# Scheduling of the transposed bias columns and their scaled copy in the Scalar engine's setup, two-layer gated cross-attention kernel

A Trainium2 kernel in raw Bass, reviewed for correctness before it was run.

## The reference

~~~python
import numpy as np
import jax
import jax.numpy as jnp
def _softmax(x, axis=-1):
    return jax.nn.softmax(x, axis=axis)
def _gelu(x):
    return jax.nn.gelu(x, approximate=True)
def _silu(x):
    return jax.nn.silu(x)
def _sigmoid(x):
    return jax.nn.sigmoid(x)
def _layernorm(x, axis=-1, eps=1e-05):
    m = jnp.mean(x, axis=axis, keepdims=True)
    v = jnp.var(x, axis=axis, keepdims=True)
    return (x - m) / jnp.sqrt(v + eps)
def _scatter_add(tgt, idx, src, axis=0):
    return tgt.at[idx].add(src)
def _segment_sum(src, seg, n):
    return jax.ops.segment_sum(src, seg, n)
kernel_name = 'mk_flamingo_gated_d2_seqx_r4_975273'
def setup_inputs(seed: int=0):
    np.random.seed(seed)
    _w = jnp.asarray
    def _rec_inputs():
        import jax
        import jax.numpy as jnp
        _rk = jax.random.key(seed)
        x = -0.0003929 + 0.9999 * jax.random.normal(jax.random.fold_in(_rk, 1), (2, 1024, 256), jnp.float32)
        _lenS = 1024 - jax.random.randint(jax.random.fold_in(_rk, 7), (2,), 0, max(1, 1024 // 4) + 1, jnp.int32)
        _lenS2 = 77 - jax.random.randint(jax.random.fold_in(_rk, 8), (2,), 0, max(1, 77 // 4) + 1, jnp.int32)
        _ctx_512P = jax.random.normal(jax.random.fold_in(_rk, 11), (2, 16, 128), jnp.float32)
        _ctx_512c = jax.random.dirichlet(jax.random.fold_in(_rk, 511), 0.3 * jnp.ones((16,), jnp.float32), (2, 77))
        _ctx_512t = jnp.einsum('bsk,bkd->bsd', _ctx_512c, _ctx_512P)
        _ctx_512t = _ctx_512t * jax.lax.rsqrt(jnp.mean(jnp.square(_ctx_512t)) + 1e-12) * 0.953939
        ctx_512 = 4.13588e-05 + 0.999923 * (_ctx_512t + 0.3 * jax.random.normal(jax.random.fold_in(_rk, 611), (2, 77, 128), jnp.float32))
        _g = jax.random.normal(jax.random.fold_in(_rk, 9001), (2, 2), jnp.float32)
        _g = jnp.sign(_g) * jnp.maximum(jnp.abs(_g), 1.0) + (_g == 0) * 1.0
        g_xattn = _g[0]
        g_ffn = _g[1]
        return (x, ctx_512, g_xattn, g_ffn)
    x, ctx_512, g_xattn, g_ffn = _rec_inputs()
    def _L0_xattn_setup():
        import jax, jax.numpy as jnp
        import numpy as np
        B, LQ, LK = (8, 512, 512)
        QD, KD, VD = (256, 128, 128)
        key = jax.random.key(seed)
        ks = jax.random.split(key, 9)
        s = 0.02
        return {'query': jax.random.normal(ks[0], (B, LQ, QD), jnp.float32), 'key': jax.random.normal(ks[1], (B, LK, KD), jnp.float32), 'value': jax.random.normal(ks[2], (B, LK, VD), jnp.float32), 'Wq': jax.random.normal(ks[3], (QD, QD), jnp.float32) * s, 'bq': jnp.zeros((QD,), jnp.float32), 'Wk': jax.random.normal(ks[4], (KD, QD), jnp.float32) * s, 'bk': jnp.zeros((QD,), jnp.float32), 'Wv': jax.random.normal(ks[5], (VD, QD), jnp.float32) * s, 'bv': jnp.zeros((QD,), jnp.float32)}
    _L0_xattn_all = _L0_xattn_setup()
    _L0_xattn_in = {k: v for k, v in _L0_xattn_all.items() if k in ('Wq', 'bq', 'Wk', 'bk', 'Wv', 'bv')}
    del _L0_xattn_all
    def _L0_ffn_setup():
        import jax, jax.numpy as jnp
        import numpy as np
        MANT_BITS = 8
        _PWL_X = jnp.linspace(-4.0, 4.0, 33, dtype=jnp.float32)
        _PWL_Y = 0.5 * _PWL_X * (1.0 + jax.lax.erf(_PWL_X / jnp.sqrt(jnp.float32(2.0))))
        def float2fix(x, mantissa_bits):
            s = jnp.float32(2.0 ** mantissa_bits)
            q = jnp.round(x * s) / s
            return x + jax.lax.stop_gradient(q - x)
        def pwlin_gelu_basic(x, mantissa_bits_in, mantissa_bits_out):
            xq = float2fix(x, mantissa_bits_in)
            y = jnp.interp(xq, _PWL_X, _PWL_Y)
            y = jnp.where(xq > 4.0, xq, jnp.where(xq < -4.0, jnp.float32(0.0), y))
            return float2fix(y, mantissa_bits_out)
        key = jax.random.key(seed)
        k_x, k_w1, k_b1, k_w2, k_b2 = jax.random.split(key, 5)
        dim, ff_dim = (256, 1024)
        B, S = (32, 128)
        sc1 = 1.0 / np.sqrt(dim)
        sc2 = 1.0 / np.sqrt(ff_dim)
        return {'x': jax.random.normal(k_x, (B, S, dim), dtype=jnp.float32), 'w1': jax.random.uniform(k_w1, (dim, ff_dim), jnp.float32, -sc1, sc1), 'b1': jax.random.uniform(k_b1, (ff_dim,), jnp.float32, -sc1, sc1), 'w2': jax.random.uniform(k_w2, (ff_dim, dim), jnp.float32, -sc2, sc2), 'b2': jax.random.uniform(k_b2, (dim,), jnp.float32, -sc2, sc2)}
    _L0_ffn_all = _L0_ffn_setup()
    _L0_ffn_in = {k: v for k, v in _L0_ffn_all.items() if k in ('w1', 'b1', 'w2', 'b2')}
    del _L0_ffn_all
    def _L1_xattn_setup():
        import jax, jax.numpy as jnp
        import numpy as np
        HEADS = 16
        D_MODEL = 256
        IMG_MODEL = 128
        D_K = D_MODEL // HEADS
        key = jax.random.key(seed)
        ks = jax.random.split(key, 12)
        B, LQ, LKV = (8, 512, 256)
        s_dm = 1.0 / np.sqrt(D_MODEL)
        s_im = 1.0 / np.sqrt(IMG_MODEL)
        return {'q': jax.random.normal(ks[0], (B, LQ, D_MODEL), jnp.float32), 'k': jax.random.normal(ks[1], (B, LKV, IMG_MODEL), jnp.float32), 'v': jax.random.normal(ks[2], (B, LKV, IMG_MODEL), jnp.float32), 'Wq': jax.random.normal(ks[3], (D_MODEL, D_MODEL), jnp.float32) * s_dm, 'bq': jnp.zeros((D_MODEL,), jnp.float32), 'Wk': jax.random.normal(ks[4], (IMG_MODEL, D_MODEL), jnp.float32) * s_im, 'bk': jnp.zeros((D_MODEL,), jnp.float32), 'Wv': jax.random.normal(ks[5], (IMG_MODEL, D_MODEL), jnp.float32) * s_im, 'bv': jnp.zeros((D_MODEL,), jnp.float32), 'Wo': jax.random.normal(ks[6], (D_MODEL, D_MODEL), jnp.float32) * s_dm, 'bo': jnp.zeros((D_MODEL,), jnp.float32)}
    _L1_xattn_all = _L1_xattn_setup()
    _L1_xattn_in = {k: v for k, v in _L1_xattn_all.items() if k in ('Wq', 'bq', 'Wk', 'bk', 'Wv', 'bv', 'Wo', 'bo')}
    del _L1_xattn_all
    def _L1_ffn_setup():
        import math
        import jax, jax.numpy as jnp
        import numpy as np
        K = 2
        CAP_FACTOR = 1.0
        EPS = 1e-09
        key = jax.random.key(seed)
        ks = jax.random.split(key, 6)
        B, S, D, H, E = (4, 512, 256, 1024, 8)
        x = jax.random.normal(ks[0], (B, S, D), jnp.float32)
        wg = jax.random.normal(ks[1], (D, E), jnp.float32) * 0.02
        w1 = jax.random.normal(ks[2], (E, D, H), jnp.float32) * 0.02
        b1 = jnp.zeros((E, H), jnp.float32)
        w2 = jax.random.normal(ks[3], (E, H, D), jnp.float32) * 0.02
        b2 = jnp.zeros((E, D), jnp.float32)
        return {'x': x, 'wg': wg, 'w1': w1, 'b1': b1, 'w2': w2, 'b2': b2}
    _L1_ffn_all = _L1_ffn_setup()
    _L1_ffn_in = {k: v for k, v in _L1_ffn_all.items() if k in ('wg', 'w1', 'b1', 'w2', 'b2')}
    del _L1_ffn_all
    return {'x': x, 'ctx_512': ctx_512, 'g_xattn': g_xattn, 'g_ffn': g_ffn, 'L0_xattn_Wq': _L0_xattn_in['Wq'], 'L0_xattn_bq': _L0_xattn_in['bq'], 'L0_xattn_Wk': _L0_xattn_in['Wk'], 'L0_xattn_bk': _L0_xattn_in['bk'], 'L0_xattn_Wv': _L0_xattn_in['Wv'], 'L0_xattn_bv': _L0_xattn_in['bv'], 'L0_ffn_w1': _L0_ffn_in['w1'], 'L0_ffn_b1': _L0_ffn_in['b1'], 'L0_ffn_w2': _L0_ffn_in['w2'], 'L0_ffn_b2': _L0_ffn_in['b2'], 'L1_xattn_Wq': _L1_xattn_in['Wq'], 'L1_xattn_bq': _L1_xattn_in['bq'], 'L1_xattn_Wk': _L1_xattn_in['Wk'], 'L1_xattn_bk': _L1_xattn_in['bk'], 'L1_xattn_Wv': _L1_xattn_in['Wv'], 'L1_xattn_bv': _L1_xattn_in['bv'], 'L1_xattn_Wo': _L1_xattn_in['Wo'], 'L1_xattn_bo': _L1_xattn_in['bo'], 'L1_ffn_wg': _L1_ffn_in['wg'], 'L1_ffn_w1': _L1_ffn_in['w1'], 'L1_ffn_b1': _L1_ffn_in['b1'], 'L1_ffn_w2': _L1_ffn_in['w2'], 'L1_ffn_b2': _L1_ffn_in['b2']}
def reference(x, ctx_512, g_xattn, g_ffn, L0_xattn_Wq, L0_xattn_bq, L0_xattn_Wk, L0_xattn_bk, L0_xattn_Wv, L0_xattn_bv, L0_ffn_w1, L0_ffn_b1, L0_ffn_w2, L0_ffn_b2, L1_xattn_Wq, L1_xattn_bq, L1_xattn_Wk, L1_xattn_bk, L1_xattn_Wv, L1_xattn_bv, L1_xattn_Wo, L1_xattn_bo, L1_ffn_wg, L1_ffn_w1, L1_ffn_b1, L1_ffn_w2, L1_ffn_b2):
    import jax
    import jax.numpy as jnp
    def _L0_xattn_ref(query, key, value, Wq, bq, Wk, bk, Wv, bv):
        import jax, jax.numpy as jnp
        import numpy as np
        B, LQ, LK = (8, 512, 512)
        QD, KD, VD = (256, 128, 128)
        q = jnp.einsum('bld,de->ble', query, Wq) + bq
        k = jnp.einsum('bld,de->ble', key, Wk) + bk
        v = jnp.einsum('bld,de->ble', value, Wv) + bv
        scores = jnp.einsum('bqe,bke->bqk', q, k)
        attn = jax.nn.softmax(scores, axis=-1)
        out = jnp.einsum('bqk,bke->bqe', attn, v)
        return out
    def _L0_ffn_ref(x, w1, b1, w2, b2):
        import jax, jax.numpy as jnp
        import numpy as np
        MANT_BITS = 8
        _PWL_X = jnp.linspace(-4.0, 4.0, 33, dtype=jnp.float32)
        _PWL_Y = 0.5 * _PWL_X * (1.0 + jax.lax.erf(_PWL_X / jnp.sqrt(jnp.float32(2.0))))
        def float2fix(x, mantissa_bits):
            s = jnp.float32(2.0 ** mantissa_bits)
            q = jnp.round(x * s) / s
            return x + jax.lax.stop_gradient(q - x)
        def pwlin_gelu_basic(x, mantissa_bits_in, mantissa_bits_out):
            xq = float2fix(x, mantissa_bits_in)
            y = jnp.interp(xq, _PWL_X, _PWL_Y)
            y = jnp.where(xq > 4.0, xq, jnp.where(xq < -4.0, jnp.float32(0.0), y))
            return float2fix(y, mantissa_bits_out)
        h = jnp.einsum('bsd,df->bsf', x, w1) + b1
        h = float2fix(h, MANT_BITS)
        h = pwlin_gelu_basic(h, MANT_BITS, MANT_BITS)
        h = float2fix(h, MANT_BITS)
        out = jnp.einsum('bsf,fd->bsd', h, w2) + b2
        return float2fix(out, MANT_BITS)
    def _L1_xattn_ref(q, k, v, Wq, bq, Wk, bk, Wv, bv, Wo, bo):
        import jax, jax.numpy as jnp
        import numpy as np
        HEADS = 16
        D_MODEL = 256
        IMG_MODEL = 128
        D_K = D_MODEL // HEADS
        B, LQ, _ = q.shape
        LKV = k.shape[1]
        qh = (q @ Wq + bq).reshape(B, LQ, HEADS, D_K).transpose(0, 2, 1, 3)
        kh = (k @ Wk + bk).reshape(B, LKV, HEADS, D_K).transpose(0, 2, 1, 3)
        vh = (v @ Wv + bv).reshape(B, LKV, HEADS, D_K).transpose(0, 2, 1, 3)
        scale = 1.0 / np.sqrt(D_K)
        scores = jnp.einsum('bhqd,bhkd->bhqk', qh, kh) * scale
        attn = jax.nn.softmax(scores, axis=-1)
        out = jnp.einsum('bhqk,bhkd->bhqd', attn, vh)
        concat = out.transpose(0, 2, 1, 3).reshape(B, LQ, D_MODEL)
        return concat @ Wo + bo
    def _L1_ffn_ref(x, wg, w1, b1, w2, b2):
        import math
        import jax, jax.numpy as jnp
        import numpy as np
        K = 2
        CAP_FACTOR = 1.0
        EPS = 1e-09
        B, S, D = x.shape
        E = wg.shape[1]
        xt = x.reshape(-1, D)
        N = xt.shape[0]
        cap = int(math.ceil(CAP_FACTOR * K * N / E))
        logits = xt.astype(jnp.float32) @ wg.astype(jnp.float32)
        scores = jax.nn.softmax(logits, axis=-1)
        gvals, gidx = jax.lax.top_k(scores, K)
        gvals = gvals / jnp.clip(gvals.sum(-1, keepdims=True), EPS)
        offset = jnp.zeros((E,), jnp.int32)
        pos_l, keep_l = ([], [])
        for kk in range(K):
            m = jax.nn.one_hot(gidx[:, kk], E, dtype=jnp.int32)
            loc = jnp.cumsum(m, axis=0) - 1 + offset[None, :]
            offset = offset + m.sum(axis=0)
            pos = jnp.take_along_axis(loc, gidx[:, kk:kk + 1], axis=1)[:, 0]
            keep = pos < cap
            pos_l.append(jnp.where(keep, pos, 0))
            keep_l.append(keep)
        pos = jnp.stack(pos_l, axis=1)
        keep = jnp.stack(keep_l, axis=1)
        gvals = gvals * keep
        e_flat = gidx.reshape(-1)
        p_flat = pos.reshape(-1)
        kmask = keep.reshape(-1).astype(x.dtype)
        x_rep = jnp.repeat(xt, K, axis=0)
        disp = jnp.zeros((E, cap, D), x.dtype).at[e_flat, p_flat].add(x_rep * kmask[:, None])
        h = jax.nn.gelu(jnp.einsum('ecd,edh->ech', disp, w1) + b1[:, None, :], approximate=False)
        y = jnp.einsum('ech,ehd->ecd', h, w2) + b2[:, None, :]
        yk = y[e_flat, p_flat]
        w = gvals.reshape(-1).astype(x.dtype)
        out = (yk * w[:, None]).reshape(N, K, D).sum(axis=1)
        return out.reshape(B, S, D)
    x = x + jnp.tanh(g_xattn[0]) * _L0_xattn_ref(_layernorm(x, axis=-1), ctx_512, ctx_512, L0_xattn_Wq, L0_xattn_bq, L0_xattn_Wk, L0_xattn_bk, L0_xattn_Wv, L0_xattn_bv)
    x = x + jnp.tanh(g_ffn[0]) * _L0_ffn_ref(_layernorm(x, axis=-1), L0_ffn_w1, L0_ffn_b1, L0_ffn_w2, L0_ffn_b2)
    x = x + jnp.tanh(g_xattn[1]) * _L1_xattn_ref(_layernorm(x, axis=-1), ctx_512, ctx_512, L1_xattn_Wq, L1_xattn_bq, L1_xattn_Wk, L1_xattn_bk, L1_xattn_Wv, L1_xattn_bv, L1_xattn_Wo, L1_xattn_bo)
    x = x + jnp.tanh(g_ffn[1]) * _L1_ffn_ref(_layernorm(x, axis=-1), L1_ffn_wg, L1_ffn_w1, L1_ffn_b1, L1_ffn_w2, L1_ffn_b2)
    return x
_drawn_inputs = setup_inputs
def setup_inputs(seed=0):
    import zlib
    import numpy as np
    out = dict(_drawn_inputs(seed))
    spreads = {'g_ffn': (-1.0, 0.6),
     'L0_xattn_bq': (0.0, 0.369),
     'L0_xattn_bk': (0.0, 0.8),
     'L0_xattn_bv': (0.0, 0.1),
     'L1_xattn_bq': (0.0, 0.325),
     'L1_xattn_bk': (0.0, 0.8),
     'L1_xattn_bv': (0.0, 0.1),
     'L1_xattn_bo': (0.0, 0.1),
     'L1_ffn_b1': (0.0, 0.477),
     'L1_ffn_b2': (0.0, 0.1)}
    factors = {'L0_ffn_b1': 5.125, 'L0_ffn_b2': 4.05}
    for name, (base, spread) in spreads.items():
        noise = np.random.default_rng([zlib.crc32(name.encode()), seed]).standard_normal(out[name].shape)
        drawn = base * np.exp(spread * noise) if base else spread * noise
        out[name] = jnp.asarray(drawn.astype(out[name].dtype))
    for name, factor in factors.items():
        out[name] = (out[name] * factor).astype(out[name].dtype)
    return out
~~~

## The kernel before

This version read memory that it had not written, or went out of bounds:

~~~text
RuntimeError: Attempt to read data for sbuf tensor biasT (id: 26) accessed memory that's uninitialized
~~~

Parts that the change does not touch are left out, as marked.

~~~python
from contextlib import ExitStack
import concourse.bass as bass
from concourse import mybir
F32 = mybir.dt.float32
F32R = mybir.dt.float32r
BF16 = mybir.dt.bfloat16
I32 = mybir.dt.int32
U32 = mybir.dt.uint32
I16 = mybir.dt.int16
U16 = mybir.dt.uint16
ALU = mybir.AluOpType
ACT = mybir.ActivationFunctionType
AX_X = mybir.AxisListType.X
P = 128
GRID0 = 1.5 * 2.0 ** 23
STEP = 0.25
HALF_SHIFT = 10
LN_EPS = 1e-5
GATE_EPS = 1e-9
ORDER = [0, 1, 2, 3, 5, 6, 7, 8, 4, 9]
ROUNDS = ([(0, c) for c in range(4)] + [(1, c) for c in range(4)]
          + [(2, 0), (2, 1), (2, 2), (3, 0), (2, 3), (3, 1), (3, 2), (3, 3), (3, 4)])
PIECES = [(0, 4), (4, 4), (8, 4), (12, 2), (14, 2)]
APPLY_AT, COLUMNS_AT, TOP_AT = {7: 0, 11: 1, 15: 2}, {1: 0, 4: 1, 8: 2, 12: 3}, {7: 0, 11: 1, 13: 2, 16: 3}
HIGH_AT = [1, 3, 5, 7, 9, 11, 13, 14]
LAG, LAG_B = 3, 4
def bcast(ap, shape):
    return ap.to_broadcast(shape)
def flamingo_gated_two_layers(nc, x, ctx_512, g_xattn, g_ffn,
                              Wq0, bq0, Wk0, bk0, Wv0, bv0, w1_0, b1_0, w2_0, b2_0,
                              Wq1, bq1, Wk1, bk1, Wv1, bv1, Wo1, bo1, wg, w1, b1, w2, b2, out):
    B, S, D = x.shape
    KEYS, CD = ctx_512.shape[1:]
    FF = w1_0.shape[1]
    NE = wg.shape[1]
    TOK = B * S
    NT = TOK // P
    NC = NT // 4
    KD = D // P
    PAIRS = FF // (2 * P)
    HEADS, HD = 16, D // 16
    HH = HEADS // KD
    HK = HH * KEYS
    KP = KEYS + 1
    KJ = -(-HK // P)
    CAP = 2 * TOK // NE
    SLOT_TILES = NE * CAP // P
    NB_PAIRS = NC * PAIRS
    RING = 2 * PAIRS
    BLOCKS = [(0, 0, 2), (0, 2, 2)] + [(e, 0, 4) for e in range(1, NE - 1)] + [(NE - 1, 0, 2), (NE - 1, 2, 2)]
    INPUTS = [(0, 0, 2), (0, 2, 2)] + [(e, 0, 4) for e in range(1, NE)]
    NG = len(BLOCKS) * PAIRS
    NS = 8
# ... lines 54 to 57 left out
    normed_rows = nc.dram_tensor("normed_rows", [TOK, D], F32).ap()
    normed_tiles = normed_rows.rearrange("(t p) d -> p t d", p=P)
    with ExitStack() as ctx:
        def sb(name, shape, dt=F32):
            return ctx.enter_context(nc.sbuf_tensor(name, shape, dt))
        def sem(name):
            return ctx.enter_context(nc.semaphore(name))
# ... lines 65 to 84 left out
        NBR = 4 + 8 + 8 * NE + 8
        biasT = sb("biasT", [P, NBR])
        ident = sb("ident", [P, P])
        tri = sb("tri", [P, P], BF16)
# ... lines 89 to 102 left out
        bo_unit = sb("bo_unit", [P, KD])
        b1_units = sb("b1_units", [P, 2 * PAIRS])
        spread = sb("spread", [P, 4])
        slot_gate = sb("slot_gate", [P, SLOT_TILES])
        src_idx = sb("src_idx", [P, SLOT_TILES], I32)
        dst_idx = sb("dst_idx", [P, SLOT_TILES], I32)
        PS = ctx.enter_context(nc.psum_tensor("PS", [P, 8, 512], F32))
        BK0, BQ0, B1_0, B1 = 0, 2, 4, 12
        BQ1, BK1, BV1, BO1 = [B1 + 8 * NE + 2 * i for i in range(4)]
        def view(a, *shape):
# ... lines 113 to 149 left out
        KW = take(1, KD, 2, KEYS)
# ... lines 151 to 217 left out
        T = PS[:, 0:2, :]
        H = PS[:, 2:6, :].rearrange("p (s f) n -> p s f n", s=2)
        O = PS[:, 6:8, :].rearrange("p b (t d) -> p (b t) d", d=D)
        SA_pad = [PS[:, 2 + 2 * i, 0:4 * KP].rearrange("p (t n) -> p t n", t=4) for i in range(2)]
        SA = [s[:, :, 0:KEYS] for s in SA_pad]
        ATA = [PS[:, 3 + 2 * i, :] for i in range(2)]
        TQ = PS[:, 0, :]
        SC = PS[:, 1:5, :]
# ... lines 226 to 228 left out
        LG = TQ[:, 0:4 * NE].rearrange("p (t e) -> p t e", t=4)
# ... lines 230 to 283 left out
        shift_ready = sem("shift_ready")
        units_ready = sem("units_ready")
        knot_ready = sem("knot_ready")
        gelu_ready = sem("gelu_ready")
# ... lines 288 to 344 left out
        NR = len(ROUNDS)
# ... lines 346 to 387 left out
        INPUT_AT = [None, 1] + [PAIRS * (e + 1) - 2 for e in range(1, NE)]
# ... lines 389 to 394 left out
        PLACES = [(j, h) for j in range(KJ) for h in range(HH) if KEYS * h < min(P * (j + 1), HK) and KEYS * (h + 1) > P * j]
        @block.sync
        def _(sp):
# ... lines 398 to 414 left out
            later(wk1_sb, Wk1)
            later(bias_rows[B1_0 - 4:B1_0 + 4, :], rows(b1_0))
            later(bias_rows[B1 - 4:B1 - 4 + 8 * NE, :], b1.rearrange("e (r p) -> (e r) p", p=P))
            for at_row, src in ((BQ1, bq1), (BK1, bk1), (BV1, bv1), (BO1, bo1)):
# ... lines 419 to 464 left out
            load_unit(2 * PAIRS + 2)
            save(1)
            load_unit(2 * PAIRS + 3)
            save(2)
            sp.wait_ge(c_scores, NT)
            sp.dma_start(b2e_bc, b2.rearrange("e d -> (e d)").partition_broadcast(P)
                         .rearrange("p (e d) -> p e d", e=NE)).then_inc(b2e_loaded, 16)
            save(3)
            save(4)
            for u in range(3 * PAIRS, (NE + 1) * PAIRS):
                load_unit(u)
        @block.gpsimd
        def _(pool):
            def link(ins, n=[0]):
                n[0] += 1
                ins.then_inc(pool_chain, 1)
                pool.wait_ge(pool_chain, n[0])
            pool.memset(minus_half[:, :], -0.5).then_inc(consts_made, 1)
            link(pool.memset(ident[:, :], 0.0))
            pool.affine_select(out=ident[:, :], in_=ident[:, :], compare_op=ALU.not_equal, fill=1.0,
                               base=0, pattern=[[-1, P]], channel_multiplier=1).then_inc(consts_made, 1)
            link(pool.memset(ones_row[:, :], 1.0))
            link(pool.memset(headmask, 1.0))
            link(pool.affine_select(out=headmask, in_=headmask, compare_op=ALU.is_ge, fill=0.0,
                                    base=0, pattern=[[-HD, HH]], channel_multiplier=1))
            pool.affine_select(out=headmask, in_=headmask, compare_op=ALU.is_ge, fill=0.0,
                               base=HD - 1, pattern=[[HD, HH]], channel_multiplier=-1).then_inc(consts_made, 1)
            link(pool.memset(rowmask, 1.0))
            link(pool.affine_select(out=rowmask, in_=rowmask, compare_op=ALU.is_ge, fill=0.0,
                                    base=0, pattern=[[P, KJ], [-KEYS, HH]], channel_multiplier=1))
            pool.affine_select(out=rowmask, in_=rowmask, compare_op=ALU.is_ge, fill=0.0,
                               base=KEYS - 1, pattern=[[-P, KJ], [KEYS, HH]],
                               channel_multiplier=-1).then_inc(consts_made, 1)
            pool.memset(ones_bf[:, :], 1.0).then_inc(consts_made, 1)
            link(pool.memset(tri[:, :], 0.0))
            pool.affine_select(out=tri[:, :], in_=tri[:, :], compare_op=ALU.is_ge, fill=-1.0,
                               base=-1, pattern=[[1, P]], channel_multiplier=-1).then_inc(consts_made, 1)
            link(pool.memset(tri_up[:, :], 0.0))
            pool.affine_select(out=tri_up[:, :], in_=tri_up[:, :], compare_op=ALU.is_ge, fill=1.0,
                               base=-1, pattern=[[1, P]], channel_multiplier=-1).then_inc(consts_made, 1)
            pool.wait_ge(consts_made, 7)
            def power(r):
                pool.wait_ge(var_ready, r + 1)
                n = tiles_of(r)[1]
                pool.tensor_tensor(rstd[:, r % NS, 0:n], ve[:, r % NS, 0:n], minus_half[:, 0:n],
                                   ALU.pow).then_inc(rstd_ready, 1)
            def low_parts(u, a=0, b=2):
                if a == 0:
                    pool.wait_ge(w_hi_ready, u + 1)
                ins = pool.tensor_tensor(w_lo[:, u % RING, a:b, :, :].rearrange("p a b c -> p (a b c)"),
                                         w_raw[:, u % 2, a:b, :, :].rearrange("p a b c -> p (a b c)"),
                                         w_hi[:, u % RING, a:b, :, :].rearrange("p a b c -> p (a b c)").bitcast(F32),
                                         ALU.subtract)
                if b == 2:
                    ins.then_inc(w_lo_ready, 1)
            power(0)
            power(1)
            pool.wait_ge(xn_ready, 2)
            pool.memset(Vblk[:, :, :, 0:P], 0.0).then_inc(vblk_zeroed, 1)
            power(2)
            for c in range(1, NC):
                pool.wait_ge(a_scores, c + 1)
                low_parts(c - 1, 0, 1)
                power(c + 2)
                low_parts(c - 1, 1, 2)
            pool.wait_ge(knot_ready, 1)
            low_parts(NC - 1)
            power(NC + 2)
            power(NC + 3)
            power(2 * NC)
            pool.wait_ge(hT_used, NB_PAIRS)
            flag = dict(allow_small_or_imprecise_dtypes=True)
            pool.iota(iota_e, pattern=[[1, NE]], base=0, channel_multiplier=0, **flag).then_inc(rt_consts, 1)
            pool.iota(tile_of, pattern=[[0, 2], [1, NT]], base=0, channel_multiplier=0, **flag).then_inc(rt_consts, 1)
            pool.iota(places, pattern=[[1, P], [0, 2]], base=0, channel_multiplier=0, **flag).then_inc(rt_consts, 1)
            pool.iota(part1, pattern=[[1, 1]], base=1, channel_multiplier=1, **flag).then_inc(rt_consts, 1)
            link(pool.memset(notfirst, 1.0))
            pool.memset(notfirst[:, :, 0:1], 0.0).then_inc(rt_consts, 1)
            def low_beside(i, t):
                pool.wait_ge(c_max, KD * t + 1)
                low_parts(PAIRS + i)
            power(round_of(2, 1))
            low_beside(0, 2)
            low_beside(1, 4)
            power(round_of(2, 2))
            low_beside(2, 6)
            power(round_of(3, 0))
            low_beside(3, 8)
            power(round_of(2, 3))
            low_beside(4, 10)
            power(round_of(3, 1))
            low_beside(5, 12)
            low_beside(6, 14)
            power(round_of(3, 2))
            low_beside(7, 15)
            power(round_of(3, 3))
            power(round_of(3, 4))
            def gather(i):
                if i == 0:
                    pool.wait_ge(idx_ready, 1)
                    for r in (NR, NR + 1):
                        pool.wait_ge(xn_saved[r % 2], 16 * saves_before(r))
                pool.wait_ge(tr_ready, turns_to(NR + i - 2))
                e, first, count = INPUTS[i]
                for j in range(count):
                    a = 4 * e + first + j
                    pool.indirect_dma_start(xn[:, (NR + i) % 2, j, :], None, normed_rows,
                                            bass.IndirectOffsetOnAxis(ap=src_idx[:, a:a + 1].bitcast(U32), axis=0),
                                            bounds_check=TOK - 1, oob_is_err=False).then_inc(gathered[i % 2][j], 16)
            def scatter(e):
                if e == 0:
                    pool.wait_ge(out_init, 16 * len(PIECES))
                else:
                    pool.wait_ge(added, 64 * e)
                for j in range(4):
                    a = 4 * e + j
                    pool.wait_ge(y_ready, a + 1)
                    pool.indirect_dma_start(out_rows,
                                            bass.IndirectOffsetOnAxis(ap=dst_idx[:, a:a + 1].bitcast(U32), axis=0),
                                            yD[:, e % 2, j, :], None, bounds_check=TOK - 1, oob_is_err=False,
                                            compute_op=ALU.add).then_inc(added, 16)
            for i in range(3):
                gather(i)
            for e in range(NE):
                if e + 3 < len(INPUTS):
                    gather(e + 3)
                scatter(e)
            pool.wait_ge(added, 64 * NE)
        @block.scalar
        def _(act):
            def link(ins, n=[0]):
                n[0] += 1
                ins.then_inc(act_chain, 1)
                act.wait_ge(act_chain, n[0])
            def x_hi(r):
                act.wait_ge(tr_ready, turns_to(r))
                if r >= 2:
                    round_used(act, r - 2)
                n = P * tiles_of(r)[1]
                act.activation(xT_hi[:, r % 2, :, 0:n], T[:, :, 0:n], ACT.Copy).then_inc(xhi_ready, 1)
            def x_hi_half(r, half):
                act.wait_ge(tr_ready, turns_to(r) - 1 + half)
                if half == 0:
                    round_used(act, r - 2)
                turned, columns = half_turned(half)
                act.activation(xT_hi[:, r % 2, :, columns], turned, ACT.Copy).then_inc(xhi_ready, 1)
            def x_rest(r):
                act.wait_ge(rest_ready, r - NC)
                act.activation(xT_lo[:, r % 2, :, :], T, ACT.Copy).then_inc(xlo_ready, 1)
            def x_copy(r):
                act.wait_ge(tr_ready, r + 1)
                if r >= 2:
                    round_used(act, r - 2)
                act.activation((xT_even, xT_odd)[r % 2], T, ACT.Copy).then_inc(xlo_ready, 1)
            def high_parts(u):
                act.wait_ge(raw_loaded[u % 2], 32 * (u // 2 + 1))
                if u == RING - 1:
                    act.wait_ge(a_scores, NC)
                if u >= RING:
                    v = u - RING
                    act.wait_ge(hT_used, NB_PAIRS if v < PAIRS else NB_PAIRS + v + 1)
                act.activation(w_hi[:, u % RING, :, :, :].rearrange("p a b c -> p (a b c)"),
                               w_raw[:, u % 2, :, :, :].rearrange("p a b c -> p (a b c)"),
                               ACT.Copy).then_inc(w_hi_ready, 1)
            act.dma_start(ctx_sb[0:KEYS, :, :], ctx_512.rearrange("b k d -> k b d")).then_inc(ctx_loaded, 16)
            act.dma_start(wk0_sb, Wk0).then_inc(ctx_loaded, 16)
            for at_row, src in ((BK0, bk0), (BQ0, bq0)):
                act.dma_start(bias_rows0[at_row:at_row + 2, :], src.rearrange("(r p) -> r p", p=P)).then_inc(b0_loaded, 16)
            act.wait_ge(setup_psum, 1)
            act.activation(ctxT, PS[:, 2, 0:2 * KEYS].rearrange("p (b k) -> p b k", b=2), ACT.Copy).then_inc(ctx_copied, 1)
            act.wait_ge(setup_psum, 2)
            act.activation(biasT[:, 0:4], PS[:, 4, 320:324], ACT.Copy).then_inc(ctx_copied, 1)
            act.wait_ge(ctx_copied, 2)
            for m in range(KD):
                ins = act.activation(KT0[:, m, :], PS[:, 4, m * 2 * KEYS:(m + 1) * 2 * KEYS], ACT.Identity,
                                     bias=biasT[:, BK0 + m:BK0 + m + 1])
            ins.then_inc(kt_copied, 1)
            act.wait_ge(setup_psum, 3)
            act.activation(wqT, PS[:, 3, :].rearrange("p (k d) -> p k d", k=KD), ACT.Copy).then_inc(wqT_copied, 1)
            x_copy(0)
            act.wait_ge(setup_psum, 4)
            act.wait_ge(ones_ready, 1)
            act.activation(bq_hl, PS[0:33, 5, 0:2 * KEYS].rearrange("p (b k) -> p b k", b=2), ACT.Copy).then_inc(kw_copied, 1)
            act.activation(KW, PS[:, 6, 0:KD * 2 * KEYS].rearrange("p (m b k) -> p m b k", m=KD, b=2),
                           ACT.Copy).then_inc(kw_copied, 1)
            act.wait_ge(v0_loaded, 16 * N_V0)
            act.activation(tg[:, :], gates[:, :], ACT.Tanh).then_inc(tanh_ready, 1)
            act.wait_ge(v1_psum, 1)
            act.activation(V1[0:KEYS, :, :], PS[0:KEYS, 7, :].rearrange("p (b d) -> p b d", b=2),
                           ACT.Copy).then_inc(v1_copied, 1)
            def exponentials(c):
                act.wait_ge(a_max, c + 1)
                if c >= 1:
                    act.wait_ge(a_tr, c)
                for i in range(4):
                    act.activation(eA[:, i, :], SA[c % 2][:, i, :], ACT.Exp, bias=soft[:, c % 2, 0, i:i + 1],
                                   accum_out=soft[:, c % 2, 1, i:i + 1]).then_inc(a_exp, 1)
            def first_values():
                act.wait_ge(setup_psum, 5)
                act.wait_ge(tanh_ready, 1)
                act.activation(b1_units[:, :], biasT[:, B1_0:B1_0 + 2 * PAIRS], ACT.Copy, scale=256.0
                               ).then_inc(units_ready, 1)
                act.activation(V0[0:KEYS, :, :], PS[0:KEYS, 6, :].rearrange("p (b d) -> p b d", b=2), ACT.Copy,
                               scale=tg[0:KEYS, 0:1]).then_inc(v0_copied, 1)
            def second_keys():
                act.wait_ge(setup_psum, 6)
                act.activation(biasT[:, 4:NBR], PS[:, 5, 320:320 + NBR - 4], ACT.Copy).then_inc(bias_copied, 1)
                act.wait_ge(bias_copied, 1)
                act.wait_ge(par_ready, 1)
                for h in range(2):
                    ins = act.activation(parbk[:, h, :], biasT[:, BK1:BK1 + KD], ACT.Copy, scale=par[:, h:h + 1])
                link(ins)
                for m in range(KD):
                    for h in range(2):
                        act.activation(Kpar[:, m, :, h, :], PS[:, 5, m * 2 * KEYS:(m + 1) * 2 * KEYS]
                                       .rearrange("p (b k) -> p b k", b=2), ACT.Identity, scale=par[:, h:h + 1],
                                       bias=parbk[:, h, m:m + 1]).then_inc(keys_placed, 1)
            for c in range(NC):
                exponentials(c)
                if c + 1 < NC:
                    x_copy(c + 1)
                else:
                    x_hi(NC)
                    act.activation(small[:, 20:21], small[:, 16:17], ACT.Gelu)
                if c == 0:
                    first_values()
                act.wait_ge(a_tr, c + 1)
                act.activation(eAT[0:KEYS, :], ATA[c % 2][0:KEYS, :], ACT.Copy).then_inc(a_trcopied, 1)
                if c == 0:
                    second_keys()
                high_parts(c)
            def apply(r):
                act.wait_ge(shift_ready, 1 if r < 2 * NC else 2)
                act.wait_ge(tr_ready, turns_to(r - 2))
                c = ROUNDS[r][1]
                if r >= NC + 3:
                    act.wait_ge(x2_ready, r - NC - 2)
                for i in range(4):
                    ins = act.activation(xn[:, r % 2, i, :], xr[:, 4 * c + i, :], ACT.Identity,
                                         bias=shift_by[:, r % 4, i:i + 1], scale=rstd[:, r % NS, i:i + 1])
                ins.then_inc(xn_ready, 1)
            def apply_last():
                r = NR - 1
                first, n = tiles_of(r)
                act.wait_ge(shift_ready, 3)
                act.wait_ge(tr_ready, turns_to(r - 2))
                act.wait_ge(xn_saved[r % 2], 16 * saves_before(r))
                for i in range(n):
                    ins = act.activation(xn[:, r % 2, i, :], xr[:, first + i, :], ACT.Identity,
                                         bias=shift_by[:, r % 4, i:i + 1], scale=rstd[:, r % NS, i:i + 1])
                ins.then_inc(xn_ready, 1)
            def to_grid(g):
                act.wait_ge(hid_ready, g + 1)
                if g >= 2:
                    act.wait_ge(weighted, g - 1)
                if g == 0:
                    act.wait_ge(units_ready, 1)
                for f in range(2):
                    at = 2 * (g % PAIRS) + f
                    ins = act.activation(aB[:, g % 2, f, :].bitcast(I32), H[:, g % 2, f, :], ACT.Identity,
                                         scale=256.0, bias=b1_units[:, at:at + 1])
                ins.then_inc(grid_ready, 1)
            def ffn_output(c):
                act.wait_ge(hT_used, PAIRS * (c + 1))
                act.wait_ge(tr_ready, NC + c + 2)
                act.activation(xn[:, (c + 1) % 2, :, :].bitcast(I32), O, ACT.Copy, scale=256.0).then_inc(o_free, 1)
            def copy_queries(c, m):
                act.wait_ge(q_ready, KD * c + m + 1)
                act.activation(qT[:, m, :], T[:, m, :] if c == 0 else TQ, ACT.Identity,
                               bias=biasT[:, BQ1 + m:BQ1 + m + 1]).then_inc(q_copied, 1)
            act.activation(minus_ident, ident[:, :], ACT.Copy, scale=-1.0).then_inc(minus_ready, 1)
            to_grid(0)
            for g in range(NB_PAIRS + 1):
                r = NC + g // PAIRS + 1
                if g < NB_PAIRS:
                    act.wait_ge(knot_ready, g + 1)
                    if g >= 2:
                        act.wait_ge(quant_ready, g - 1)
                    if g == 1:
                        act.wait_ge(v1_placed, 16 * len(PLACES))
                    knot = halves(aB[:, g % 2, :, :].bitcast(I16))[:, :, 1]
                    for end, dst in enumerate((g0B, kB)):
                        act.activation(dst[:, g % 2, :, :].rearrange("p f n -> p (f n)"), knot, ACT.Gelu,
                                       bias=small[:, 16 + end:17 + end], scale=STEP).then_inc(gelu_ready, 1)
                    if g + 1 < NB_PAIRS:
                        to_grid(g + 1)
                    if g == PAIRS - 1:
                        act.wait_ge(bo_psum, 1)
                        act.activation(bo_bc[:, :], T[:, 0, 0:D + NE], ACT.Copy).then_inc(bo_ready, 1)
                        act.activation(woT, T[:, 1, :], ACT.Copy).then_inc(woT_copied, 1)
                    if g == PAIRS + 2:
                        act.wait_ge(wp_psum, 1)
                        act.activation(wo[:, :, D:D + NE], T[:, 0, 0:KD * NE].rearrange("p (k e) -> p k e", k=KD),
                                       ACT.Copy, scale=tg[:, 1:2]).then_inc(wp_ready, 1)
                    if g == 2 * PAIRS + 2:
                        act.wait_ge(wp_psum, 2)
                        act.activation(bo_bc[:, D:D + NE], T[:, 0, 0:NE], ACT.Copy).then_inc(wp_ready, 1)
                if g == NB_PAIRS:
                    for m in range(KD):
                        copy_queries(0, m)
                if g >= 1:
                    k = g - 1
                    act.wait_ge(quant_ready, k + 1)
                    if k >= 4:
                        act.wait_ge(hT_used, k - 3)
                    act.activation(hT_hi[:, k % 4, :, :], hB[:, k % 2, :, :].bitcast(I32), ACT.Copy,
                                   scale=2.0 ** -8).then_inc(hhi_ready, 1)
                if g % PAIRS == 2 and PAIRS < g < NB_PAIRS:
                    ffn_output(g // PAIRS - 1)
                if g < NB_PAIRS:
                    if g % PAIRS == 0:
                        x_hi(r)
                    if g % PAIRS == 1:
                        x_rest(r)
                    if g % PAIRS == PAIRS - 1 and r < 2 * NC:
                        apply(r + 1)
            def copy_logits(c):
                act.wait_ge(lgT_ready, c + 1)
                if c >= 1:
                    act.wait_ge(lg_ready, c)
                act.activation(lgT[0:NE, :], T[0:NE, 0, :], ACT.Copy).then_inc(lgT_copied, 1)
            for t in range(NT + 2):
                if 1 <= t <= NT:
                    s = t - 1
                    act.wait_ge(c_trA, 2 * s + 1)
                    if s >= 1:
                        act.wait_ge(c_pv, s)
                    act.activation(eT[:, 0:4, :], AT0.rearrange("p (j n) -> p j n", j=4),
                                   ACT.Copy).then_inc(c_copA, 1)
                    act.wait_ge(c_trB, s + 1)
                    act.activation(eT[:, 4:8, :], AT1.rearrange("p (j n) -> p j n", j=4),
                                   ACT.Copy).then_inc(c_copB, 1)
                    act.wait_ge(c_trA, 2 * s + 2)
                    n = HK - (KJ - 1) * P
                    act.activation(eT[0:n, 8:10, :], AT0[0:n, 0:2 * P].rearrange("p (j n) -> p j n", j=2),
                                   ACT.Copy).then_inc(c_copA, 1)
                c = t // 4
                if t >= 2:
                    s = t - 2
                    act.wait_ge(c_ctr, s + 1)
                    act.activation(concT[:, s % 2, :, :], AT0[:, 256:512].rearrange("p (k n) -> p k n", k=2),
                                   ACT.Copy).then_inc(c_ctcopied, 1)
                if t < NT:
                    for m in range(KD):
                        heads = slice(HH * m, HH * m + HH)
                        act.wait_ge(c_shift, KD * t + m + 1)
                        act.activation(eC[:, t % 2, heads, :], eC[:, t % 2, heads, :], ACT.Exp, scale=HD ** -0.5
                                       ).then_inc(c_exp, 1)
                        if t % 4 == 2 and c + 1 < NC:
                            x_hi_half(round_of(2, c + 1), m)
                        if t % 4 == 3 and c + 1 < NC:
                            copy_queries(c + 1, m)
                        if m == 0 and t in COLUMNS_AT:
                            copy_logits(COLUMNS_AT[t])
                    if t == 0:
                        ffn_output(NC - 1)
                    if t == 1:
                        act.wait_ge(hT_used, NB_PAIRS)
                    if t in HIGH_AT:
                        high_parts(PAIRS + HIGH_AT.index(t))
            apply_last()
            act.wait_ge(rt_consts, 5)
            act.wait_ge(rt_tile, 1)
            act.activation(sel_tok[:, 0, :, :, :], onehotA, ACT.Copy, scale=part1).then_inc(rt_sel, 1)
            act.wait_ge(rt_in, 1)
            act.activation(elog, elog, ACT.Exp).then_inc(rt_exp, 1)
            x_hi(NR)
            for G in range(NG):
                e, p, _, n, _ = step_of(G)
                act.wait_ge(hid_ready, NB_PAIRS + G + 1)
                if G >= 2:
                    act.wait_ge(hlo_ready, NB_PAIRS + G - 1)
                for f in range(2):
                    col = B1 + 8 * e + 2 * p + f
                    act.activation(gD[:, G % 2, f, 0:P * n], H[:, G % 2, f, 0:P * n], ACT.Gelu,
                                   bias=biasT[:, col:col + 1]).then_inc(e_gelu, 1)
                if G in INPUT_AT:
                    x_hi(NR + INPUT_AT.index(G))
                u = 2 * PAIRS + G - LAG - 1
                if 3 * PAIRS <= u < (NE + 1) * PAIRS:
                    high_parts(u)
        @block.vector
        def _(dve):
            marks = [0]
            def mark(ins):
                marks[0] += 1
                ins.then_inc(dve_chain, 1)
                return marks[0]
            def link(ins):
                dve.wait_ge(dve_chain, mark(ins))
            def row_stats(r, i):
                stage, c = ROUNDS[r]
                first = tiles_of(r)[0]
                if stage == 3:
                    dve.wait_ge(x3_ready, first + i + 1)
                else:
                    x_ready(dve, stage, c)
                return dve.bn_stats(st[:, r % 2, i, :], xr[:, first + i, :])
            def variances(r, ins):
                if r >= NS:
                    dve.wait_ge(rstd_ready, r - NS + 1)
                link(ins)
                n = tiles_of(r)[1]
                for i in range(n):
                    ins = dve.bn_aggr(mv[:, r % NS, i, :], st[:, r % 2, i, :])
                link(ins)
                dve.tensor_scalar(ve[:, r % NS, 0:n], mv[:, r % NS, 0:n, 1], LN_EPS, None,
                                  ALU.add).then_inc(var_ready, 1)
            def stats(r):
# ... lines 874 to 921 left out
            def centre_gate():
                dve.wait_ge(bo_ready, 1)
                dve.scalar_tensor_tensor(out=wg_raw[:, :, :],
                                         in0=bcast(bo_bc[:, D:D + NE].unsqueeze(1), [P, KD, NE]), scalar=-1.0 / D,
                                         in1=wg_raw[:, :, :], op0=ALU.mult, op1=ALU.add).then_inc(wg_ready, 1)
                dve.tensor_scalar(bo_unit[:, :], biasT[:, BO1:BO1 + KD], tg[:, 1:2], None, ALU.mult).then_inc(wg_ready, 1)
            def split_gate():
                dve.wait_ge(wg_ready, 2)
# ... lines 930 to 1280 left out
        def _(pe):
# ... lines 1282 to 1354 left out
            for k in range(KD):
                pe.matmul(PS[0:33, 5, 0:2 * KEYS], bcast(biasT[:, BQ0 + k:BQ0 + k + 1], [P, 33]), KT0[:, k, :],
                          start=(k == 0), stop=(k == KD - 1))
            pe.wait_ge(wqT_copied, 1)
# ... lines 1359 to 1394 left out
            def output_bias():
# ... lines 1396 to 1398 left out
                for k in range(KD):
                    ins = pe.matmul(T[:, 0, 0:D], bcast(biasT[:, BV1 + k:BV1 + k + 1], [P, P]), wo[:, k, 0:D],
                                    start=False, stop=(k == KD - 1))
                pe.wait_ge(query_loaded, 32)
# ... lines 1403 to 1415 left out
            def gate_constant():
# ... lines 1417 to 1421 left out
                for k in range(KD):
                    ins = pe.matmul(T[:, 0, 0:NE], bcast(biasT[:, BV1 + k:BV1 + k + 1], [P, P]), wo[:, k, D:D + NE],
                                    start=False, stop=(k == KD - 1))
                ins.then_inc(wp_psum, 1)
# ... lines 1426 to 1699 left out
_INS = ["x", "ctx_512", "g_xattn", "g_ffn",
# ... lines 1701 to 1705 left out
def kernel(**inputs):
# ... lines 1707 to 1711 left out
    for name in _INS:
        a = np.ascontiguousarray(inputs[name])
        arrays[f"in_{name}"] = a
        args.append(nc.dram_tensor(f"in_{name}", a.shape, mybir.dt.from_np(a.dtype), kind="ExternalInput").ap())
    out = nc.dram_tensor("out", inputs["x"].shape, F32, kind="ExternalOutput").ap()
# ... lines 1717 to 1720 left out
~~~

## The change

The biases are transposed into `biasT` in two steps. The four columns that the first attention needs are copied early, and the other eighty are copied inside `second_keys`, off the critical path. The change builds `b1_units`, the first feed-forward bias scaled by 256 for the fixed-point grid, directly after the late copy and its `bias_copied` wait. `first_values` is left with only the gated value copy, and `to_grid` still waits on `units_ready`.

~~~diff
--- before.py
+++ after.py
@@ -661,16 +661,16 @@
                                    accum_out=soft[:, c % 2, 1, i:i + 1]).then_inc(a_exp, 1)
             def first_values():
                 act.wait_ge(setup_psum, 5)
                 act.wait_ge(tanh_ready, 1)
-                act.activation(b1_units[:, :], biasT[:, B1_0:B1_0 + 2 * PAIRS], ACT.Copy, scale=256.0
-                               ).then_inc(units_ready, 1)
                 act.activation(V0[0:KEYS, :, :], PS[0:KEYS, 6, :].rearrange("p (b d) -> p b d", b=2), ACT.Copy,
                                scale=tg[0:KEYS, 0:1]).then_inc(v0_copied, 1)
             def second_keys():
                 act.wait_ge(setup_psum, 6)
                 act.activation(biasT[:, 4:NBR], PS[:, 5, 320:320 + NBR - 4], ACT.Copy).then_inc(bias_copied, 1)
                 act.wait_ge(bias_copied, 1)
+                act.activation(b1_units[:, :], biasT[:, B1_0:B1_0 + 2 * PAIRS], ACT.Copy, scale=256.0
+                               ).then_inc(units_ready, 1)
                 act.wait_ge(par_ready, 1)
                 for h in range(2):
                     ins = act.activation(parbk[:, h, :], biasT[:, BK1:BK1 + KD], ACT.Copy, scale=par[:, h:h + 1])
                 link(ins)
~~~

## The check

The check is the build for the chip, then a run in the instruction-level simulator with its race detector on. The run must end, and the outputs must be finite and agree with the reference within bounds. The ways it can end:

A. it passes
B. a data race: two accesses to the same memory (SBUF, PSUM or DRAM) that nothing orders, a PSUM bank conflict among them
C. a semaphore race: a wait that different increments can meet, or an increment or clear that is not ordered with a wait and can change what the wait sees
D. deadlock or hang: instructions wait on each other for ever, whether the build finds the cycle, the simulator stops, or the run times out
E. NaN or inf turns up in an output or on the way
F. wrong values: finite, but they differ from the reference by more than the check allows
G. a read of memory that was never written or still holds another tile's data, or an access out of bounds
H. the build refuses the kernel: no space, an operand or instruction that the hardware rules do not allow, or a check of the builder such as low-precision accumulation
I. the chip stops the program with an error

## The review, before the run

**`biasT` coverage.** `NBR` is 4 + 8 + 64 + 8 = 84 with NE = 8. ACT writes columns 0:4 from `PS[:, 4, 320:324]` after `setup_psum` 2. It writes columns 4:84 from `PS[:, 5, 320:400]` after `setup_psum` 6. `b1_units` reads `B1_0:B1_0 + 2 * PAIRS`, which is 4:12, entirely in the late part. In the old order `first_values` read those columns before `second_keys` wrote them, which matches the reported error. In the new order the read follows `act.wait_ge(bias_copied, 1)`, and the late copy is what increments that semaphore. The same-engine read after write is therefore ordered by a semaphore as well as by position.

**Other readers of `biasT`.**
- `KT0` uses BK0 (0:2) after `ctx_copied` 2. Both increments come from ACT, and the second is the early `biasT` copy. Safe.
- PE's broadcast of BQ0 (2:4) multiplies by `KT0`, itself made after that wait. Safe, provided the hidden PE lines wait on `kt_copied`.
- `parbk` (BK1 = 78), `copy_queries` (BQ1 = 76) and the expert Gelu (12:76) all run on ACT after the `bias_copied` wait. Safe.
- `bo_unit` on the Vector engine (BO1 = 82) follows `bo_ready`. ACT raises that long after its own `bias_copied` wait, so the order is transitive.
- PE's `output_bias` and `gate_constant` read BV1 = 80. Their leading waits are hidden. For the layer-0 loop to finish, PE must consume `a_trcopied` for c ≥ 1, and ACT raises that after `second_keys`. The late copy is then ordered before them.

**`b1_units` and `units_ready`.** There is one writer and one increment, since `second_keys` runs only for `c == 0`. The one visible wait is in `to_grid` for `g == 0`, which asks for 1. `to_grid(0)` comes after the whole `for c in range(NC)` loop on the same engine, so moving the increment later cannot block it. Later `to_grid` calls inherit the order. The buffer is never rewritten.

**`first_values` after removal.** It still waits `setup_psum` 5 and `tanh_ready` 1, and `V0` needs both: bank 6 and `tg`. `v0_copied` comes no later than before.

**Deadlock.** The moved instruction needs only `bias_copied`, which ACT has already waited for. It sits before `act.wait_ge(par_ready, 1)`, but it gates nothing that produces `par`. No new wait edge appears. The `setup_psum` 6 wait existed before, but the old run may have stopped before reaching it. A cycle there would need PE to put that increment behind something ACT gives only after `second_keys`, and the visible code shows no such thing.

**PSUM.** The moved instruction reads SBUF and touches no bank. In bank 5 the second keys take columns 0:308 and the biases 320:400, so they are disjoint. ACT reads both after `setup_psum` 6. The layer-0 transpose target `ATA[1]` is also bank 5, so PE must hold the c = 1 transposes until `keys_placed`. That wait is hidden and untouched. The early split uses the same layout in bank 4 (308 columns, then 320:324), and ACT reads it before the point where the old version stopped.

**Row layout of the late biases.** `bias_rows[B1_0 - 4:B1_0 + 4, :]` is rows 0:8 for 1024 biases. `bias_rows[B1 - 4:...]` is rows 8:72 for eight experts. The last four pairs fill 72:80 if they also subtract 4. That gives 80 rows for 80 columns. Safe on what is shown.

**Numerics.** `to_grid` computes 256·h + `b1_units` with `b1_units` = 256·b1. Scaling by a power of two is exact, and the move changes no value.

**Least trusted place.** The PE side of the late bias transposes deserves the least trust: its load wait, its place before `setup_psum` 6, and the hold on bank 5 before c = 1. It is hidden, and the failed run may not have exercised it. The change itself closes the reported read with a direct wait.

Chances: A 0.84, B 0.04, C 0.01, D 0.03, E 0.01, F 0.04, G 0.02, H 0.01, I 0.00.

Forecast: A

## The result

The version passed the check. It also gave the right result on a Trainium2 chip.

## Why

The earlier version stopped on a read of `biasT` bytes that nothing had written. The order of code on the Scalar engine accounts for it.

With FF = 1024, `PAIRS` is 4. With `B1_0` = 4, the operand `biasT[:, B1_0:B1_0 + 2 * PAIRS]` is columns 4:12. Before the change, the only printed write of `biasT` ahead of this read was `act.activation(biasT[:, 0:4], PS[:, 4, 320:324], ACT.Copy)`. Columns 4:84 are written in `second_keys`. In the trip c = 0, `second_keys` comes after `first_values` on the same engine. The old read therefore preceded its writer in every run, whatever the timing.

**The moved read.** It now follows `act.activation(biasT[:, 4:NBR], PS[:, 5, 320:320 + NBR - 4], ACT.Copy).then_inc(bias_copied, 1)` and `act.wait_ge(bias_copied, 1)`. The semaphore is raised when the copy completes, so the order does not rest on program position alone. Two small slips would have lost this. Placed above the copy, the read meets the same unwritten columns. Placed between the copy and the wait, it has only same-engine order. The Trainium skill's page "VectorE: DVE Perf Modes" reports that such order let stale data through between two Vector instructions, and in a Scalar case where an accumulator output fed the next instruction's scale.

**The consumer of `b1_units`.** `to_grid` holds `if g == 0: act.wait_ge(units_ready, 1)`. Both uses of `second_keys` and `first_values` are under `if c == 0`, so the printed code makes one write and one increment. `to_grid(0)` stands after the whole `for c in range(NC)` loop on the same engine. The later increment thus still comes before the wait in code order, and cannot block it.

**No new wait.** The moved instruction needs only `bias_copied`, which the code already waited for. Its position before `act.wait_ge(par_ready, 1)` does not matter in the code shown: the printed waiter on `units_ready` is `to_grid`. `first_values` keeps `setup_psum` 5 and `tanh_ready`, the two things the `V0` copy needs.

**Other readers of the late columns.** `parbk` (from 78), `copy_queries` (from 76) and the expert Gelu (12:76) are all later on the Scalar engine. `bo_unit` (from 82) waits for `bo_ready`, which the Scalar engine raises after its `bias_copied` wait. The two readers of `BV1` on the Tensor engine have left-out leading waits. The pass shows that no race was reported there, but not which line prevents it.

**Bank 5.** The key product uses columns 0:308 and the late biases 320:400, so the two reads do not overlap. `ATA[1]` is the same bank, used by the c = 1 trip. What holds those transposes back until `keys_placed` lies in left-out code. The run with the race detector on reported no race there. The right result on the chip agrees with that, but does not by itself show the order.

**Numbers.** The copy reads the same columns with the same scale, so `b1_units` has the same values wherever the copy stands after their writer; `scale=256.0` is a power of two, so the product is exact. The `Identity` in `to_grid` then adds 256·b1 to 256·h.

The earlier error names `biasT` but not the instruction. That the failing read was the `b1_units` copy follows from the order of code and from the pass after only that instruction moved.

## On a chip

This version also gave the right result on a Trainium2 chip. That result does not cover other timings. The skill's PSUM page says that within a process PSUM keeps what the previous kernel left and that engine collisions in a bank depend on overlap in time. For unwritten SBUF on the chip, nothing shown says that a read would be reported as it was in the simulator.

## The review in hindsight

The review was right, and the step that decided it was working out column numbers. It put `b1_units` at 4:12, "entirely in the late part", and set that against the two writes 0:4 and 4:84. This explains the earlier error and shows that the moved read stands behind its only printed writer.

The second useful step was following the increment to its wait: "`to_grid(0)` comes after the whole `for c in range(NC)` loop on the same engine, so moving the increment later cannot block it." That closes the deadlock question for the moved increment from printed code; what raises `setup_psum` 6 lies in left-out lines.

The review also checked every other printed reader of the late columns, not only the moved one. That matters because the first reported read can hide later ones. Its place of least trust, the Tensor engine's bias transposes and the hold on bank 5, could not be closed from the printed lines, and it said so. The check reported no fault there.

## What to carry to other kernels

When a buffer is filled in parts at different times, write down the index range of each write and of each read, and compare them in the engine's own order of code. When a read is moved to follow its writer, check that it also stands behind a wait on the writer's completion. Then check the semaphore it raises: a waiter on the same engine must come later in code order, and a waiter on another engine must not hold back anything that the moved instruction now waits for. After one unwritten read is repaired, check all other readers of the same part, since the run stopped at the first.
